# A change to a kernel

A Trainium2 kernel in raw Bass. Each change is traced through the code before it is run; then its result is given, and at the end why.

## The inputs

The reference program's inputs, by name, type and shape:

~~~text
x: float32 [4, 256, 256]
fside_BxS2xS2_0: float32 [4, 256, 256]
ctx_1024: float32 [4, 256, 128]
L0_attn_Wq: float32 [256, 256]
L0_attn_Wk: float32 [256, 256]
L0_attn_Wv: float32 [256, 256]
L0_attn_Wo: float32 [256, 256]
L0_ffn_w_gate: float32 [256, 1024]
L0_ffn_w_up: float32 [256, 1024]
L0_ffn_w_down: float32 [1024, 256]
L1_attn_norm_w: float32 [256]
L1_attn_W_skip: float32 [512, 256]
L1_attn_W_in: float32 [512, 256]
L1_attn_conv_w: float32 [512, 1, 4]
L1_attn_conv_b: float32 [512]
L1_attn_W_d1: float32 [128, 512]
L1_attn_W_d2: float32 [512, 128]
L1_attn_b_d2: float32 [512]
L1_attn_W_Bm: float32 [16, 512]
L1_attn_W_Cm: float32 [16, 512]
L1_attn_A_log: float32 [512, 16]
L1_attn_W_D: float32 [512]
L1_attn_W_out: float32 [256, 512]
L1_xattn_Wq: float32 [128, 128]
L1_xattn_bq: float32 [128]
L1_xattn_Wk: float32 [128, 128]
L1_xattn_bk: float32 [128]
L1_ffn_router_weight: float32 [32, 256]
L1_ffn_w_gate: float32 [32, 256, 96]
L1_ffn_w_up: float32 [32, 256, 96]
L1_ffn_w_down: float32 [32, 96, 256]
L1_ffn_sw_gate: float32 [256, 512]
L1_ffn_sw_up: float32 [256, 512]
L1_ffn_sw_down: float32 [512, 256]
L1_ffn_sgate_w: float32 [256, 1]
~~~

## The kernel

This version passes the check below. Parts that the changes do not touch are left out, as marked.

~~~python
from contextlib import ExitStack, contextmanager
import numpy as np
import concourse.bass as bass
from concourse import mybir
F32 = mybir.dt.float32
BF16 = mybir.dt.bfloat16
F32R = mybir.dt.float32r
ALU = mybir.AluOpType
ACT = mybir.ActivationFunctionType
AX = mybir.AxisListType
P = 128
B, S, D = 4, 256, 256
TT = S // P
# ... lines 14 to 19 left out
EI, NS, R, KC = 512, 16, 128, 4
KE = EI // P
# ... lines 22 to 32 left out
NQ = 4
# ... lines 34 to 39 left out
    def __init__(self, sem, per, lanes=1):
        self.sem, self.steps, self.per = sem, per, per * lanes
    def credit(self, eng, passes=1):
        eng.sem_inc(self.sem, passes * self.per)
    def now(self, eng, i, k, lane=0):
        eng.wait_ge(self.sem, (i + 1) * self.per + lane * self.steps + k + 1)
    def before(self, eng, i, k, lane=0):
# ... lines 47 to 51 left out
def buffers(ctx, nc):
    def sb(name, shape, dt=F32):
        return ctx.enter_context(nc.sbuf_tensor(name, shape, dt))
    def ps(name, banks=1):
        return ctx.enter_context(nc.psum_tensor(name, [P, 512 * banks], F32))
# ... lines 57 to 64 left out
        for sem in self.stale:
# ... lines 66 to 68 left out
        for sem in self.cleared:
            self.nc.release_semaphore(sem)
        self.cleared, self.stale, self.used = [], self.stale + self.used, []
class Norm:
    def __init__(self, ctx, nc):
        sb, _ = buffers(ctx, nc)
        self.nc, self.sems = nc, Semaphores(nc)
        self.X = sb("X", [P, B, TT, D])
# ... lines 77 to 83 left out
        self.half = sb("plus_half", [P, B * TT])
# ... lines 85 to 87 left out
        self.ident = sb("identity", [P, P])
        self.ones = sb("ones", [P, P])
        sem = lambda n: nc.alloc_semaphore(n)
# ... lines 91 to 99 left out
    def statistics(self, eng, r, b):
        with fresh_addresses(self.nc):
            for h in range(TT):
                eng.bn_stats(self.stats[:, b * TT + h, :], self.X[:, b, h, :]).then_inc(self.stats_ready, 1)
    def vector(self, eng, r, beside=None):
# ... lines 105 to 119 left out
    def gpsimd(self, eng, r):
# ... lines 121 to 123 left out
        eng.tensor_scalar(self.ve[:, :], self.mv[:, :, 1], EPS_LN, None, ALU.add).then_inc(self.ve_ready, 1)
# ... lines 125 to 129 left out
    def tensor(self, eng, r, banks, src=None, ready=None, per=1):
# ... lines 131 to 145 left out
    def scalar(self, eng, r, banks, scale=None, after=None):
# ... lines 147 to 158 left out
def split_product(eng, out, terms, start=True, stop=True):
    parts = [(a, b) for sh, sl, mh, ml in terms for a, b in ((sh, mh), (sh, ml), (sl, mh))]
    for s, (a, b) in enumerate(parts):
        mm = eng.matmul(out, a, b, start=(start and s == 0), stop=(stop and s == len(parts) - 1), skip_group_check=True)
    return mm
class SplitX:
    def __init__(self, nm, sb, name):
        self.nm = nm
        self.high, self.low = (sb(f"{name}_x_{n}", [P, KD, T], F32R) for n in ("high", "low"))
        self.high_ready, self.low_ready = (nm.sems.new(f"{name}_x_{n}_ready") for n in ("high", "low"))
    def half(self, k, i):
        return tuple(x[:, k, i * HALF:(i + 1) * HALF] for x in (self.high, self.low))
    def scalar(self, eng, r, b):
        if b % 2:
            at = slice((b - 1) * S, (b + 1) * S)
            eng.wait_ge(self.nm.xnT_ready, r * B + b + 1)
            eng.activation(self.high[:, :, at], self.nm.xnT[:, :, at], ACT.Copy).then_inc(self.high_ready, 1)
# ... lines 176 to 193 left out
    sb, _ = buffers(ctx, nc)
    return {n: (sb(n, shape), nc.alloc_semaphore(f"{n}_loaded")) for n, shape in shapes}
def load_weights(eng, w, dram):
    for name, (tile, sem) in w.items():
        eng.dma_start(tile[(slice(None),) * len(tile.shape)], dram[name]).then_inc(sem, 16)
def attention(nc, nm, w, split, dram):
    with ExitStack() as ctx:
        sb, ps = buffers(ctx, nc)
# ... lines 202 to 210 left out
        rows = sb("a_neg_max_rows", [P, 2, S], F32R)
# ... lines 212 to 219 left out
        sem = lambda n: nm.sems.new(n)
        wq_scaled, masks_in, v_ones, zeroed, ones_r = (sem(f"a_{n}") for n in ("wq_scaled", "masks_in", "v_ones", "zeroed", "ones_r"))
        w_high, w_low = ({e: sem(f"a_{e}_{n}") for e in ("wq", "wk")} for n in ("high", "low"))
        pj_ps, high_r, part_r, v_ps, v_sb, s_ps, mx_r, nt_ps, row_r, t_ps, ex_r = (
            sem(f"a_{n}") for n in ("proj_ps", "high_r", "part_r", "v_ps", "v_sb", "scores_ps", "max_r", "max_ps", "rows_r",
# ... lines 225 to 245 left out
        def _(eng):
            for b in range(B):
                eng.dma_start(nm.X[:, b, :, :], dram["x"][b]).then_inc(nm.x_loaded[b], 16)
# ... lines 249 to 251 left out
        def _(eng):
            nm.sems.clear_stale(eng)
            eng.memset(nm.mhalf[:, :], -0.5).then_inc(nm.consts, 1)
            eng.memset(nm.half[:, :], 0.5).then_inc(nm.consts, 1)
            eng.memset(nm.ones[:, :], 1.0).then_inc(nm.consts, 1)
            eng.memset(nm.ident[:, :], 0.0).then_inc(nm.consts, 1)
# ... lines 258 to 284 left out
        def _(eng):
# ... lines 286 to 300 left out
            def scores(step, pair):
                b, g = step // G, step % G
                eng.wait_ge(part_r, 4 * b + 2 * (g // 2) + 2)
# ... lines 304 to 312 left out
            def turn_max(step):
# ... lines 314 to 316 left out
                else:
                    eng.wait_ge(part_r, 2)
# ... lines 319 to 336 left out
            def values(step):
# ... lines 338 to 341 left out
                else:
                    eng.wait_ge(part_r, 3)
# ... lines 344 to 355 left out
            def turn_out(b):
                eng.wait_ge(nrm_r, G * b + G)
                if b < B - 1:
                    eng.wait_ge(part_r, 4 * (b + 1) + 4 if b == B - 2 else 4 * (b + 2) + 2)
# ... lines 360 to 366 left out
            def project_out(b):
                eng.wait_ge(xo_sb, b + 1)
                if b < B - 2:
                    eng.wait_ge(part_r, 4 * (b + 2) + 3)
# ... lines 371 to 386 left out
            eng.wait_ge(part_r, 1)
# ... lines 388 to 390 left out
            eng.wait_ge(part_r, 4)
            eng.wait_ge(x.low_ready, 2)
            eng.wait_ge(w["wo"][1], 16)
            for step in range(STEPS):
# ... lines 395 to 400 left out
                if b + 1 < B:
                    if g == 0:
                        eng.wait_ge(v_sb, b + 1)
                        eng.wait_ge(part_r, 4 * (b + 1))
                    elif g == 1:
                        eng.wait_ge(v_sb, b + 2)
                    elif g == 2:
                        eng.wait_ge(part_r, 4 * (b + 1) + 2)
                        if b:
                            eng.wait_ge(xo_sb, b)
                    else:
                        eng.wait_ge(part_r, 4 * (b + 1) + 3)
# ... lines 413 to 420 left out
                if g == 0 and b + 1 < B:
                    eng.wait_ge(part_r, 4 * (b + 1) + 1)
# ... lines 423 to 434 left out
        def _(eng):
# ... lines 436 to 439 left out
            def parts(b, n):
                i = 4 * b + n
                eng.wait_ge(high_r, i + 1)
                at = slice(n // 2 * 2, n // 2 * 2 + 2)
                bank = bank_of(b, n)[:, :].rearrange("p (a t) -> p a t", a=2)
                if n % 2 == 0:
                    tile = Q[:, b % 2, at, :]
                    eng.scalar_tensor_tensor(tile, tile.bitcast(F32), masks[:, 0:1], bank, ALU.mult, ALU.add).then_inc(part_r, 1)
                else:
                    eng.tensor_tensor(KL[:, b % 2, at, :], bank, KH[:, b % 2, at, :].bitcast(F32), ALU.subtract).then_inc(part_r, 1)
# ... lines 450 to 473 left out
            def add(b):
                eng.wait_ge(o_ps, b + 1)
                eng.tensor_tensor(nm.X[:, b, :, :], nm.X[:, b, :, :],
                                  PJ[:, :].rearrange("p (h f) -> p h f", h=TT), ALU.add).then_inc(x_added, 1)
                eng.wait_ge(x_added, b + 1)
                nm.statistics(eng, 1, b)
            def weight_amax(b):
# ... lines 481 to 483 left out
                for at, channels in ((slice(0, 2), w["fsT"][0][:, b, :, :]), (slice(2, 3), w["ctxT"][0][:, b, :])):
                    eng.tensor_reduce(w_amax[:, b, at], channels, AX.X, ALU.max, apply_absolute_value=True).then_inc(w_amax_r, 1)
# ... lines 486 to 513 left out
        def _(eng):
            wq, loaded = w["wq"]
            eng.wait_ge(loaded, 16)
            eng.activation(wq[:, :, :], wq[:, :, :], ACT.Copy, scale=HD ** -0.5).then_inc(wq_scaled, 1)
            eng.wait_ge(wq_scaled, 1)
            for name in ("wq", "wk"):
                eng.wait_ge(w[name][1], 16)
                for k in range(KD):
                    eng.activation(twice(wide[name][0], k), once(name, k), ACT.Copy).then_inc(w_high[name], 1)
            eng.wait_ge(nm.consts, 5)
            eng.activation(ones[:, :], nm.ones[:, :], ACT.Copy).then_inc(ones_r, 1)
            nm.scalar(eng, 0, ST, after=x.scalar)
            def high(b, n):
# ... lines 527 to 530 left out
                eng.activation((Q, KH)[n % 2][:, b % 2, n // 2 * 2:n // 2 * 2 + 2, :],
                               bank_of(b, n)[:, :].rearrange("p (a t) -> p a t", a=2), ACT.Copy).then_inc(high_r, 1)
            def keep_v(b):
# ... lines 534 to 536 left out
                eng.activation(V1[:, b % 2, :, :, 0:HD], PJ[:, :].rearrange("p (h n c) -> p h n c", h=TT, c=HD),
                               ACT.Copy).then_inc(v_sb, 1)
            def max_rows(step):
# ... lines 540 to 542 left out
                eng.activation(rows[:, step % 2, :], NT[:, 0:S], ACT.Copy).then_inc(row_r, 1)
# ... lines 544 to 549 left out
            def keep_outT(step):
# ... lines 551 to 553 left out
                eng.activation(aT[:, :], M[:, 0:S], ACT.Copy).then_inc(aT_r, 1)
            def keep_xoT(b):
# ... lines 556 to 558 left out
                eng.activation(xoT[:, :, :], PJ[:, :].rearrange("p (k t) -> p k t", k=KD), ACT.Copy).then_inc(xo_sb, 1)
# ... lines 560 to 582 left out
def quantised(nc, nm, w, dram):
    with ExitStack() as ctx:
        sb, ps = buffers(ctx, nc)
# ... lines 586 to 619 left out
        def _(eng):
            nm.gpsimd(eng, 1)
            for l in lanes:
                rt_r.of(eng, l, 0)
                eng.tensor_tensor(root[:, l, :], ratio[:, l, :], nm.half[:, 0:2], ALU.pow).then_inc(root_r.sem, 1)
            for l in lanes:
                rt2_r.of(eng, l, 0)
                eng.tensor_tensor(root2[:, l, :], ratio2[:, l, :], nm.half[:, 0:1], ALU.pow).then_inc(root2_r.sem, 1)
# ... lines 628 to 684 left out
        def _(eng):
            nm.scalar(eng, 1, K[0])
            nm.load_table(eng, ACT.Silu)
            for l in lanes:
# ... lines 689 to 692 left out
                for k in range(KD):
                    eng.activation(OP[:, l, 2 + k, :], fsT[:, l, k, :], ACT.Copy, scale=s1[:, l, k:k + 1]).then_inc(op_r.sem, 1)
            for l in lanes:
# ... lines 696 to 700 left out
                for r in range(2):
                    eng.activation(diag[:, l, r, :], nm.ident[:, :], ACT.Copy, scale=sc[:, l, r:r + 1]).then_inc(dg_r.sem, 1)
            for l in lanes:
                for o in range(2):
                    tb_r.of(eng, l, o)
                    eng.activation(QT[:, l, 2 * o:2 * o + 2, :], K[l][o][:, :].rearrange("p (k t) -> p k t", k=2),
                                   ACT.Copy, bias=-MAGIC).then_inc(qt_r.sem, 1)
            for l in lanes:
                xsr_r.of(eng, l, 0)
                eng.activation(XS[:, l, :], K[l][0][:, 0:S], ACT.Copy).then_inc(xs_r.sem, 1)
# ... lines 711 to 713 left out
            for l in lanes:
                rs2_r.of(eng, l, 0)
                tp_r.of(eng, l, 1)
                eng.activation(OP2[:, l, 0, :], aa[:, l, :], ACT.Copy, scale=rs2[:, l, 0:1]).then_inc(op2_r.sem, 1)
                eng.activation(OP2[:, l, 1, :], ctxT[:, l, :], ACT.Copy, scale=s2[:, l, 0:1]).then_inc(op2_r.sem, 1)
            for l in lanes:
# ... lines 720 to 725 left out
                for r in range(2):
                    eng.activation(diag2[:, l, r, :], nm.ident[:, :], ACT.Copy, scale=sc2[:, l, 2 + r:3 + r]).then_inc(dg2_r.sem, 1)
# ... lines 728 to 731 left out
            for l in lanes:
                wsr_r.of(eng, l, 0)
                ud_r.of(eng, l, 0)
                eng.activation(WS[:, l, :], K[l][0][:, 0:S], ACT.Copy).then_inc(ws_r.sem, 1)
        @block.vector
        def _(eng):
# ... lines 738 to 753 left out
            for l in lanes:
                for o in range(2):
                    tp_r.of(eng, l, o)
                    eng.tensor_reduce(ra[:, l, 2 * o:2 * o + 2], K[l][o][:, :].rearrange("p (r f) -> p r f", r=2),
                                      AX.X, ALU.max, apply_absolute_value=True).then_inc(ra_r.sem, 1)
# ... lines 759 to 772 left out
            for l in lanes:
# ... lines 774 to 777 left out
                eng.tensor_reduce(am2[:, l, :], aa[:, l, :], AX.X, ALU.max, apply_absolute_value=True).then_inc(am2_r.sem, 1)
# ... lines 779 to 799 left out
            for l in lanes:
                yy_r.of(eng, l, 0)
                ws_r.of(eng, l, 0)
                for h in range(TT):
                    eng.scalar_tensor_tensor(yd[:, l, h, :], K[l][1][:, h * D:(h + 1) * D], sc2[:, l, h:h + 1], WS[:, l, :],
                                             ALU.mult, ALU.mult).then_inc(y_r.sem, 1)
                y_r.of(eng, l, 1)
                eng.tensor_tensor(nm.X[:, l, :, :], nm.X[:, l, :, :], yd[:, l, :, :], ALU.add).then_inc(x_r.sem, 1)
                x_r.of(eng, l, 0)
                nm.statistics(eng, 2, l)
def sparse(nc, nm, w, dram):
    with ExitStack() as ctx:
        sb, ps = buffers(ctx, nc)
# ... lines 813 to 820 left out
        NB = 3
# ... lines 822 to 840 left out
        def _(eng):
            nm.tensor(eng, 2, OUT)
            def gates(q, j):
                u, at = 4 * q + j, (4 * (q % 2) + j) * P
                if u >= NB:
                    eng.wait_ge(sg_r, u - NB + 1)
                    eng.wait_ge(h_r, u - NB + 1)
                for bank, name, c in ((GP[u % NB], "f_gate", g_ps), (UP[u % NB], "f_up", u_ps)):
                    split_product(eng, bank[:, :], [
                        (w[name + "_high"][:, k, at:at + P], w[name + "_low"][:, k, at:at + P],
                         *x.half(k, q // 2)) for k in range(KD)]).then_inc(c, 1)
            def downs(q):
                for j in range(4):
# ... lines 854 to 859 left out
                    for t in range(NT):
                        rows = slice(t * P, (t + 1) * P)
# ... lines 862 to 873 left out
        def _(eng):
            nm.scalar(eng, 2, OUT, after=x.scalar)
            def highs(q):
                for j in range(4):
# ... lines 878 to 880 left out
                    eng.activation(HH[:, q % 2, j, :], HS[:, j, :], ACT.Copy).then_inc(hh_r, 1)
            for q in range(STEPS):
                for j in range(4):
# ... lines 884 to 887 left out
                    eng.activation(SG[:, u % 2, :], GP[u % NB][:, :], ACT.Silu).then_inc(sg_r, 1)
# ... lines 889 to 896 left out
        def _(eng):
# ... lines 898 to 904 left out
            def add(i):
                eng.wait_ge(o_ps, 2 * i + 2)
                for n in range(2):
                    b = 2 * i + n
                    eng.tensor_tensor(nm.X[:, b, :, :], nm.X[:, b, :, :], OUT[n][:, :].rearrange("p (h f) -> p h f", h=TT),
                                      ALU.add).then_inc(x_added, 1)
# ... lines 911 to 914 left out
            for q in range(STEPS):
                for j in range(4):
# ... lines 917 to 921 left out
                    eng.tensor_tensor(H[:, j, :], SG[:, u % 2, :], UP[u % NB][:, :], ALU.mult).then_inc(h_r, 1)
# ... lines 923 to 927 left out
                for j, (a, b) in enumerate(((0, 2), (5, 3), (2, 5), (4, 3))):
                    eng.tensor_tensor(W1[:, j, :], C[:, a, :], C[:, b, :], ALU.add).then_inc(w1_r, 1)
                for j, (a, b, op) in enumerate(((W1[:, 0, :], C[:, 4, :], ALU.add), (W1[:, 1, :], C[:, 0, :], ALU.subtract),
                                                (C[:, 1, :], W1[:, 2, :], ALU.subtract), (W1[:, 3, :], C[:, 1, :], ALU.add))):
# ... lines 932 to 939 left out
            add(1)
            statistics(1)
def scan_inputs(nc, nm, w, dram, keep):
    with ExitStack() as ctx:
        sb, ps = buffers(ctx, nc)
        NT = B * TT
        sq, ss, ms, rms = (sb(f"m_{n}", [P, NT]) for n in ("rstd_sq", "mean_sq", "mean_sq_eps", "rms"))
        XR = sb("m_xr", [P, B, TT, D])
# ... lines 948 to 962 left out
        IN, SK = [ps(f"m_in{n}") for n in range(2)], [ps(f"m_skip{n}") for n in range(2)]
        D2 = [ps(f"m_d2_{n}") for n in range(2)]
        D1, BC = ps("m_d1_ps"), ps("m_bc_ps")
        sem = lambda n: nm.sems.new(n)
# ... lines 967 to 976 left out
        def half(t, e, i):
# ... lines 978 to 981 left out
        def _(eng):
            for i in range(2):
                bc_r.now(eng, i, 0)
                at = slice(i * HALF, (i + 1) * HALF)
                eng.dma_start(keep.c_dram[:, at], bc[NS:2 * NS, at]).then_inc(bc_out, 16)
                eng.wait_ge(bc_out, 16 * (i + 1))
                if i == 0:
                    for m in range(2):
                        keep.load_c(eng, m)
        @block.gpsimd
        def _(eng):
# ... lines 993 to 999 left out
            eng.tensor_scalar(ms[:, :], ss[:, :], EPS_LN, None, ALU.add).then_inc(ms_ready, 1)
# ... lines 1001 to 1008 left out
            eng.tensor_tensor(nm.X[:, :, :, :], nm.X[:, :, :, :], nm.XN[:, :, :, :], ALU.add)
            nm.sems.clear_stale(eng)
        @block.tensor
        def _(eng):
# ... lines 1013 to 1018 left out
            with eng.Fori(0, 2) as i:
                eng.wait_ge(x.low_ready, i + 1)
                for e in range(KE):
                    for bank, name, out_c, used in ((IN[e % 2], "m_in", in_ps, cin_r), (SK[e % 2], "m_skip", sk_ps, gt_r)):
                        (used.now(eng, i, e - 2) if e >= 2 else used.before(eng, i, e + 2))
                        cols = slice(e * P, (e + 1) * P)
                        split_product(eng, bank[:, :], [
                            (w_high[name][:, k, cols], w_low[name][:, k, cols], half(x.high, k, i), half(x.low, k, i))
                            for k in range(KD)]).then_inc(out_c.sem, 1)
            with eng.Fori(0, 2) as i:
                d1_r.before(eng, i, 0)
                for e in range(KE):
                    x2_r.now(eng, i, e)
                    mm = eng.matmul(D1[:, :], w["m_d1"][0][:, e, :], half(keep.x2, e, i), start=(e == 0), stop=(e == KE - 1))
                mm.then_inc(d1_ps.sem, 1)
                bt_r.before(eng, i, 1)
                for e in range(KE):
                    with fresh_addresses(nc):
                        mm = eng.matmul(BC[0:2 * NS, :], w["m_bc"][0][:, e, :], half(keep.x2, e, i), start=(e == 0),
# ... lines 1038 to 1052 left out
                for k in range(2 * NBLK):
                    mm = eng.transpose(BC[:, k * NS:(k + 1) * NS],
                                       b_parts[:, k, :, :].bitcast(F32).rearrange("p g t -> p (g t)"), nm.ident[0:NS, 0:NS])
                mm.then_inc(bt_ps.sem, 1)
        @block.scalar
        def _(eng):
# ... lines 1059 to 1061 left out
            eng.activation(keep.A[:, :], a_log, ACT.Exp).then_inc(a_ready, 1)
            for e in range(KE):
                eng.activation(keep.skip[:, e, :], nm.ident[:, :], ACT.Copy, scale=w_d[:, e:e + 1])
            eng.wait_ge(w["m_wide"][1], 16)
            for n, name in enumerate(("m_in", "m_skip")):
                eng.activation(w_high[name][:, :, :], w["m_wide"][0][:, n, :, :], ACT.Copy).then_inc(w_high_ready, 1)
            nm.scalar(eng, 3, D2, norm_w, after=x.scalar)
            nm.load_table(eng, ACT.Silu)
            with eng.Fori(0, 2) as i:
                for e in range(KE):
                    in_ps.now(eng, i, e)
                    (cv_r.now(eng, i, e - 2) if e >= 2 else cv_r.before(eng, i, e + 2))
                    eng.activation(cin[:, e % 2, :, KC - 1:], IN[e % 2][:, :].rearrange("p (b t) -> p b t", b=2),
                                   ACT.Copy).then_inc(cin_r.sem, 1)
                    sk_ps.now(eng, i, e)
                    eng.activation(half(keep.gate, e, i), SK[e % 2][:, :], ACT.Silu).then_inc(gt_r.sem, 1)
                    if e:
                        cv_r.now(eng, i, e - 1)
                        eng.activation(half(keep.x2, e - 1, i), cv[:, (e - 1) % 2, :, :].rearrange("p b t -> p (b t)"),
                                       ACT.Silu, bias=conv_b[:, e - 1:e]).then_inc(x2_r.sem, 1)
                cv_r.now(eng, i, KE - 1)
                eng.activation(half(keep.x2, KE - 1, i), cv[:, (KE - 1) % 2, :, :].rearrange("p b t -> p (b t)"),
                               ACT.Silu, bias=conv_b[:, KE - 1:KE]).then_inc(x2_r.sem, 1)
            with eng.Fori(0, 2) as i:
                d1_ps.now(eng, i, 0)
                d2_ps.before(eng, i, 3)
                eng.activation(d1[:, :], D1[:, :], ACT.Copy).then_inc(d1_r.sem, 1)
                bc_ps.now(eng, i, 0)
                eng.activation(bc[:, bass.ds(i * HALF, HALF)], BC[0:2 * NS, :], ACT.Copy).then_inc(bc_r.sem, 1)
                bc_r.now(eng, i, 0)
                bt_ps.before(eng, i, 0)
                with fresh_addresses(nc):
                    eng.activation(b_parts[:, :, 0, :], b_rows(i), ACT.Copy).then_inc(bh_r.sem, 1)
# ... lines 1095 to 1106 left out
                for n in range(2):
                    turned = BC[:, n * NBLK * NS:(n + 1) * NBLK * NS].rearrange("p (k q n) -> p q k n", k=NBLK, q=NQ)
                    with fresh_addresses(nc):
                        eng.activation(keep.bT[:, bass.ds(2 * i + n, 1), :, :, :].rearrange("p a q k n -> p (a q) k n"), turned,
                                       ACT.Copy).then_inc(bt_r.sem, 1)
        @block.vector
        def _(eng):
# ... lines 1114 to 1125 left out
            eng.tensor_scalar(keep.A[:, :], keep.A[:, :], -1.0, None, ALU.mult).then_inc(a_ready, 1)
            def relu_z(i, e):
                d2_ps.now(eng, i, e)
                az_r.now(eng, i, e)
                eng.tensor_scalar(half(keep.delta, e, i), D2[e % 2][:, :], b_d2[:, e:e + 1], 0.0, ALU.add, ALU.max)\
                   .then_inc(rz_r.sem, 1)
            def delta(i, e):
                lz_r.now(eng, i, e)
                rz_r.now(eng, i, e)
                eng.tensor_tensor(half(keep.delta, e, i), half(keep.delta, e, i), lz[:, e % 2, :], ALU.add).then_inc(dl_r.sem, 1)
            with eng.Fori(0, 2) as i:
                for e in range(KE):
# ... lines 1138 to 1141 left out
                    for q in range(1, KC):
                        tap_r.now(eng, i, 3 * e + q - 1)
                        eng.scalar_tensor_tensor(cv[:, e % 2, :, :], cin[:, e % 2, :, q:q + S],
                                                 conv_w[:, e * KC + q:e * KC + q + 1], cv[:, e % 2, :, :],
                                                 ALU.mult, ALU.add).then_inc((cv_r if q == KC - 1 else tap_r).sem, 1)
# ... lines 1147 to 1155 left out
class Keep:
    def __init__(self, ctx, nc, w):
        sb, _ = buffers(ctx, nc)
        self.x2, self.gate = sb("m_x2T", [P, KE, T]), sb("m_gateT", [P, KE, T])
        self.delta = sb("m_deltaT", [P, KE, T])
        self.A = sb("m_A", [P, KE * NS])
        self.skip = sb("m_skip_diag", [P, KE, P])
        n = NS // NQ
        rows = sb("m_C", [P, 2, 2, n, S])
        third = w["m_wide"][0][:, :, :, :].rearrange("p a k e -> p (a k e)").rearrange("p (q n t) -> p q n t", q=2, n=n)
        self.C = [rows[:, 0, :, :, :], rows[:, 1, :, :, :], third]
        self.bT = sb("m_bT", [P, B, NQ, NBLK, n])
        self.c_in = [nc.alloc_semaphore(f"m_c_in{i}") for i in range(3)]
        self.c_dram = nc.dram_tensor("c_scratch", (NS, T), F32, kind="Internal").ap()
    def load_c(self, eng, m):
        n, b, half = NS // NQ, m // 2, m % 2
        rows = self.c_dram[2 * half * n:2 * (half + 1) * n, b * S:(b + 1) * S].rearrange("(q n) t -> q n t", q=2)
        eng.dma_start(self.C[m % 3], rows[None, :, :, :].to_broadcast((P, 2, n, S))).then_inc(self.c_in[m % 3], 16)
def scan(nc, nm, w, dram, keep):
    with ExitStack() as ctx:
        sb, ps = buffers(ctx, nc)
        NN = NS // NQ
        UNITS, SLOTS, PAIRS = B * KE * NQ, B * KE, B * KE * NQ // 2
        NB, ND, LAG, AHEAD = 6, 3, 5, 3
        dec = sb("m_decay", [P, ND, NN, S])
        hb = sb("m_h", [P, NB, NN, S])
        M = sb("m_b_diag", [P, 2, NQ, NBLK, TB * NN], F32R)
        ST = sb("m_dxT", [P, KE, NBLK, 2, P], F32R)
        comb = sb("m_comb", [P, TB])
        room = nm.XN[:, :, :, :].rearrange("p b h f -> p (b h f)")
        dx = room[:, 0:2 * S].rearrange("p (r t) -> p r t", r=2)
# ... lines 1187 to 1198 stand in the diff
        @block.sync
        def _(eng):
            eng.dma_start(comb[:, :], dram["comb"]).then_inc(comb_in, 16)
            keep.load_c(eng, 2)
            for m in range(3, 2 * B):
                b, half = (m - 3) // 2, (m - 3) % 2
                eng.wait_ge(p_r, (b * KE + KE - 1) * 2 + half + 1)
                keep.load_c(eng, m)
        @block.scalar
        def _(eng):
            def repeat(p):
                eng.wait_ge(dx_r, p + 1)
                if p >= 2:
                    eng.wait_ge(tp_r, p - 1)
                eng.activation(twice[:, p % 2, :, :, :],
                               dx[:, p % 2, :].rearrange("p (k t) -> p k t", t=TB)[:, :, None, :].to_broadcast((P, NBLK, 2, TB)),
                               ACT.Copy).then_inc(twice_r, 1)
            def high(p):
                eng.wait_ge(tp_r, p + 1)
                if p >= KE:
                    eng.wait_ge(u_r, NQ * (p - KE) + NQ)
                eng.activation(ST[:, p % KE, :, 0, :], TP[:, :].rearrange("p (k e) -> p k e", k=NBLK), ACT.Copy).then_inc(high_r, 1)
            def decays(k):
                b, e, q = at(k)
                if k >= ND:
                    eng.wait_ge(h_r, k - ND + 1)
                for n in range(NN):
# ... lines 1226 to 1231 stand in the diff
            decays(0)
            repeat(2)
            high(1)
            decays(1)
            high(2)
            decays(2)
            for k in range(3, UNITS):
                slot, q = (k - 3) // NQ, (k - 3) % NQ
                if q == 0 and slot + AHEAD < SLOTS:
                    repeat(slot + AHEAD)
# ... lines 1242 to 1247 stand in the diff
                b, e = p // KE, p % KE
                at_b = slice(b * S, (b + 1) * S)
                if p >= 2:
                    eng.wait_ge(twice_r, p - 1)
                eng.tensor_tensor(dx[:, p % 2, :], keep.delta[:, e, at_b], keep.x2[:, e, at_b], ALU.mult).then_inc(dx_r, 1)
            def diagonals(b, half):
                if b >= 2:
                    eng.wait_ge(u_r, (b - 2) * KE * NQ + (KE - 1) * NQ + 2 * half + 2)
                n = 2 * NBLK
                values = keep.bT[:, b, 2 * half:2 * half + 2, :, :].rearrange("p q k n -> p (q k) n")
                eng.tensor_tensor(M[:, b % 2, 2 * half:2 * half + 2, :, :].rearrange("p q k (t n) -> p (q k) t n", n=NN),
                                  values[:, :, None, :].to_broadcast((P, n, TB, NN)),
                                  comb[:, None, :, None].to_broadcast((P, n, TB, NN)), ALU.mult).then_inc(m_r, 1)
            product(0)
            product(1)
            eng.wait_ge(comb_in, 16)
            diagonals(0, 0)
            product(2)
            diagonals(0, 1)
            product(3)
            for j in range(PAIRS):
                b, e, q = at(2 * j)
                m = 2 * b + q // 2
                eng.wait_ge(h_r, 2 * j + 2)
                if e == 0:
                    eng.wait_ge(keep.c_in[m % 3], 16 * (m // 3) + 16)
                at_h = slice(2 * j % NB, 2 * j % NB + 2)
                eng.tensor_tensor(hb[:, at_h, :, :], hb[:, at_h, :, :], keep.C[m % 3], ALU.mult).then_inc(p_r, 1)
                if q == 0 and j // 2 + 4 < SLOTS:
                    product(j // 2 + 4)
                if b + 1 < B and j % 8 in (2, 4):
                    diagonals(b + 1, j % 8 // 2 - 1)
            nm.sems.clear_stale(eng)
        @block.vector
        def _(eng):
            def low(p):
                eng.wait_ge(high_r, p + 1)
                eng.tensor_tensor(ST[:, p % KE, :, 1, :], TP[:, :].rearrange("p (k e) -> p k e", k=NBLK),
# ... lines 1286 to 1300 stand in the diff
                eng.wait_ge(u_r, k + 1)
                if k >= NB:
                    eng.wait_ge(y_r, (k - NB) // 2 + 1)
                inputs = U[k % 2][:, :].rearrange("p (t n) -> p n t", n=NN)
                for n in range(NN):
                    h = eng.tensor_tensor_scan(hb[:, k % NB, n, :], dec[:, k % ND, n, :], inputs[:, n, :], 0.0, ALU.mult, ALU.add)
                h.then_inc(h_r, 1)
            for p in range(AHEAD):
                low(p)
            for k in range(UNITS):
                slot, q = k // NQ, k % NQ
                scans(k)
                if q == 3 and slot + AHEAD < SLOTS:
# ... lines 1314 to 1328 stand in the diff
            eng.wait_ge(w["m_out"][1], 16)
            def turn(p):
                eng.wait_ge(twice_r, p + 1)
                if p:
                    eng.wait_ge(low_r, p)
                for k in range(NBLK):
                    mm = eng.transpose(TP[:, k * P:(k + 1) * P], twice[:, p % 2, k, :, :].rearrange("p g t -> p (g t)"),
                                       nm.ident[:, :])
                mm.then_inc(tp_r, 1)
            def inputs(k):
                b, e, q = at(k)
                if k >= 2:
                    eng.wait_ge(h_r, k - 1)
                if q == 0:
                    eng.wait_ge(low_r, k // NQ + 1)
                if e == 0 and q % 2 == 0:
                    eng.wait_ge(m_r, 2 * b + q // 2 + 1)
                for t in range(NBLK):
                    for a in range(2):
                        mm = eng.matmul(U[k % 2][:, t * TB * NN:(t + 1) * TB * NN], ST[:, e, t, a, :], M[:, b % 2, q, t, :],
                                        start=(a == 0), stop=(a == 1))
# ... lines 1350 to 1375 stand in the diff
                slot, q = k // NQ, k % NQ
                inputs(k)
                if q == 1 and slot + AHEAD < SLOTS:
# ... lines 1379 to 1389 stand in the diff
        scan_inputs(nc, nm, w, dram, keep)
        nm.sems.next_phase()
        scan(nc, nm, w, dram, keep)
def context_attention(nc, nm, w, dram):
    with ExitStack() as ctx:
        sb, ps = buffers(ctx, nc)
        qkT = sb("c_qkT", [P, B, 2, S])
        nmax, sums, rs = sb("c_neg_max", [P, B, TT]), sb("c_sums", [P, B, TT]), sb("c_rsums", [P, B, TT])
        E, AN = sb("c_exp", [P, B, TT, S]), sb("c_probs", [P, B, TT, S])
        AT = sb("c_probsT", [P, B, KD, S])
        BANK = [ps(f"c_bank{b}") for b in range(B)]
        LN = [ps(f"c_ln{n}") for n in range(2)]
        q_ps, e_ps, t_ps, o_ps, qk_sb, ex, at_sb, mx, rs_r, an_r, x_added = (
            nm.sems.new(f"c_{n}") for n in ("qk_ps", "energy_ps", "turned_ps", "out_ps", "qk_sb", "exp", "probsT", "max",
                                            "rsums", "probs", "x_added"))
        qk = w["x_qk"][0]
        block = ctx.enter_context(nc.Block())
        @block.gpsimd
        def _(eng):
            nm.gpsimd(eng, 4)
            nm.sems.clear_stale(eng)
        @block.tensor
        def _(eng):
# ... lines 1413 to 1426 left out
            for b in range(B):
                eng.wait_ge(an_r, TT * (b + 1))
                for h in range(TT):
                    for k in range(KD):
                        mm = eng.transpose(BANK[b][:, k * S + h * P:k * S + (h + 1) * P], AN[:, b, h, k * P:(k + 1) * P],
                                           nm.ident[:, :])
# ... lines 1433 to 1443 left out
        def _(eng):
# ... lines 1445 to 1455 left out
            for b in range(B):
                eng.wait_ge(t_ps, b + 1)
                eng.activation(AT[:, b, :, :], BANK[b][:, :].rearrange("p (k t) -> p k t", k=KD), ACT.Copy).then_inc(at_sb, 1)
        @block.vector
        def _(eng):
            def maxima():
                for b in range(B):
                    eng.wait_ge(e_ps, b + 1)
                    eng.tensor_reduce(nmax[:, b, :], BANK[b][:, :].rearrange("p (h t) -> p h t", h=TT), AX.X, ALU.max,
# ... lines 1465 to 1472 left out
            for b in range(B):
                eng.wait_ge(o_ps, b + 1)
                eng.tensor_tensor(nm.X[:, b, :, :], nm.X[:, b, :, :], BANK[b][:, :].rearrange("p (h f) -> p h f", h=TT),
                                  ALU.add).then_inc(x_added, 1)
                eng.wait_ge(x_added, b + 1)
                nm.statistics(eng, 5, b)
def experts(nc, nm, w, dram, out):
    with ExitStack() as ctx:
        sb, ps = buffers(ctx, nc)
# ... lines 1482 to 1496 left out
        GP, UP = [ps(f"e_gate{n}") for n in range(2)], [ps(f"e_up{n}") for n in range(2)]
        OUT = [ps(f"e_out{n}") for n in range(4)]
        sem = lambda n: nm.sems.new(n)
# ... lines 1500 to 1523 left out
        def _(eng):
# ... lines 1525 to 1543 left out
            for b in range(B):
                eng.wait_ge(done, b + 1)
                eng.dma_start(out[b].rearrange("(h p) f -> p h f", p=P), nm.X[:, b, :, :]).then_inc(stored, 16)
# ... lines 1547 to 1565 left out
        def _(eng):
# ... lines 1567 to 1577 left out
            def turn_shares():
                eng.wait_ge(sh_r, 2)
                for t in range(NT):
                    mm = eng.transpose(OUT[2 + t // 4][0:NR, (t % 4) * P:(t % 4 + 1) * P], SH[:, t, :], nm.ident[:, :])
                mm.then_inc(sht_ps, 1)
            def down(r, h, ready, start=False, stop=False):
                ready()
                at = slice(2 * KD * P, None)
                for t in range(HT):
                    n = h * HT + t
                    rows = slice(t * P, (t + 1) * P)
                    mm = split_product(eng, OUT[n // 2][:, (n % 2) * D:(n % 2 + 1) * D],
                                       [(AH[:, h, rows], AL[:, h, rows], WH[:, r, at], WL[:, r, at])],
                                       start=(start and n % 2 == 0), stop=stop)
                mm.then_inc(dn.sem, 1)
            def chunks(i, slots, first, last):
                for u in range(2 * slots):
# ... lines 1595 to 1603 left out
                    for bank, at, cnt in ((GP[h], 0, g_ps), (UP[h], KD * P, u_ps)):
                        cols = lambda k: slice(at + k * P, at + (k + 1) * P)
                        split_product(eng, bank[:, :], [(WH[:, r, cols(k)], WL[:, r, cols(k)], *x.half(k, h))
# ... lines 1607 to 1619 left out
        def _(eng):
            for c in act:
                c.credit(eng)
            def high_weights(i, r, first):
# ... lines 1624 to 1628 left out
                eng.activation(WH[:, r % RING, :], W[:, r % RING, :], ACT.Copy).then_inc(wh_r.sem, 1)
# ... lines 1630 to 1637 left out
            for n in range(2):
                eng.wait_ge(sht_ps, 1)
                eng.activation(SHT[:, n * HALF:(n + 1) * HALF], OUT[2 + n][0:NR, :], ACT.Copy).then_inc(sht_r, 1)
            def high(i, u, ac, free):
                ac()
                free()
                eng.activation(AH[:, u % 2, :], AC[:, u % 2, :], ACT.Copy).then_inc(ah_r.sem, 1)
# ... lines 1645 to 1659 left out
        def _(eng):
# ... lines 1661 to 1676 left out
            eng.tensor_reduce(nmax[:, :], lg[:, :, 0:NX], AX.X, ALU.max, negate=True).then_inc(nmx_r, 1)
# ... lines 1678 to 1688 left out
            eng.tensor_reduce(tot[:, :], SH0[:, :, :], AX.X, ALU.add).then_inc(tot_r, 1)
# ... lines 1690 to 1713 left out
            for b in range(B):
                dn.now(eng, LAST, b // 2)
                eng.tensor_tensor(nm.X[:, b, :, :], nm.X[:, b, :, :], OUT[b][:, :].rearrange("p (h f) -> p h f", h=TT),
                                  ALU.add).then_inc(done, 1)
def build(nc, dram, out, upto=99):
    with ExitStack() as ctx:
        nm = Norm(ctx, nc)
# ... lines 1721 to 1739 left out
def layout(i):
# ... lines 1741 to 1765 left out
        "m_out": tiles(i["L1_attn_W_out"].T),
# ... lines 1767 to 1773 left out
    gate = experts(i["L1_ffn_w_gate"], i["L1_ffn_sw_gate"])
# ... lines 1775 to 1791 left out
~~~

## The check

Each version is built for the chip and then run in the instruction-level simulator with its race detector on. The run must end, and the outputs must be finite and agree with the reference within bounds. A version can fail by a data race, a semaphore race, a deadlock, NaN or inf, wrong values, a read of memory that it has not written, or a refusal by the build. The simulator fills memory that was never written with NaN and refuses most reads of bytes that still belong to an earlier tile.

## Change 1, to the kernel above

~~~diff
--- before.py
+++ after.py
@@ -1187,12 +1187,15 @@
         twice = room[:, 2 * S:6 * S].rearrange("p (r k g t) -> p r k g t", r=2, k=NBLK, g=2)
         yT = nm.xnT[:, :, :].rearrange("p r (e t) -> p r e t", e=KE)
         U = [ps(f"m_u{n}", 2) for n in range(2)]
-        Y = [ps(f"m_y_ps{n}") for n in range(2)]
-        O, TP = ps("m_out_ps"), ps("m_dxT_ps")
+        YS, YO, TP = ps("m_y_parts", 2), ps("m_y_out"), ps("m_dxT_ps")
+        y_parts = sb("m_y_parts_sb", [P, 2, 2, S])
+        swap = sb("m_swap", [P, P])
+        Y, O = YO[:, 0:S], YO[:, S:2 * S]
         sem = lambda n: nm.sems.new(n)
         dec_r, u_r, h_r, p_r, y_r, m_r = (sem(f"m_{n}_r") for n in ("decay", "u", "h", "p", "y", "diag"))
         dx_r, twice_r, high_r, low_r, tp_r = (sem(f"m_{n}") for n in ("dx_r", "dx_twice", "dxT_high", "dxT_low", "dxT_ps_r"))
         yT_r, o_r, x_r, comb_in = (sem(f"m_{n}") for n in ("yT_r", "o_r", "x_r", "comb_in"))
+        part_r, whole_r, swapped = (sem(f"m_{n}") for n in ("y_part_r", "y_whole_r", "y_swap_r"))
         block = ctx.enter_context(nc.Block())
         def at(k):
             return k // (KE * NQ), k // NQ % KE, k % NQ
@@ -1226,6 +1229,16 @@
                     s = e * NS + q * NN + n
                     a = eng.activation(dec[:, k % ND, n, :], keep.delta[:, e, b * S:(b + 1) * S], ACT.Exp, scale=keep.A[:, s:s + 1])
                 a.then_inc(dec_r, 1)
+            def parts(slot):
+                eng.wait_ge(y_r, 2 * slot + 2)
+                if slot >= 2:
+                    eng.wait_ge(whole_r, slot - 1)
+                half = slice(slot % 2 * S, (slot % 2 + 1) * S)
+                eng.activation(y_parts[:, slot % 2, :, :], YS[:, :].rearrange("p (n t) -> p n t", n=2)[:, :, half],
+                               ACT.Copy).then_inc(part_r, 1)
+            for n in range(2):
+                op = eng.activation(swap[:, n * P // 2:(n + 1) * P // 2], nm.ident[:, (1 - n) * P // 2:(2 - n) * P // 2], ACT.Copy)
+            op.then_inc(swapped, 1)
             repeat(0)
             repeat(1)
             high(0)
@@ -1242,6 +1255,10 @@
                 if q == 2 and slot + AHEAD < SLOTS:
                     high(slot + AHEAD)
                 decays(k)
+                if k % NQ == 3 and k // NQ >= 2:
+                    parts(k // NQ - 2)
+            parts(SLOTS - 2)
+            parts(SLOTS - 1)
         @block.gpsimd
         def _(eng):
             def product(p):
@@ -1286,15 +1303,14 @@
                                   ST[:, p % KE, :, 0, :].bitcast(F32), ALU.subtract).then_inc(low_r, 1)
             def gated(slot):
                 b, e = slot // KE, slot % KE
-                eng.wait_ge(y_r, 2 * slot + 2)
+                eng.wait_ge(whole_r, slot + 1)
                 if e == 0 and b >= 2:
-                    eng.wait_ge(o_r, b - 1)
-                eng.tensor_tensor(yT[:, b % 2, e, :], Y[e % 2][:, 0:S], keep.gate[:, e, b * S:(b + 1) * S],
+                    eng.wait_ge(o_r, TT * (b - 1))
+                eng.tensor_tensor(yT[:, b % 2, e, :], Y, keep.gate[:, e, b * S:(b + 1) * S],
                                   ALU.mult).then_inc(yT_r, 1)
-            def add(b):
-                eng.wait_ge(o_r, b + 1)
-                eng.tensor_tensor(nm.X[:, b, :, :], nm.X[:, b, :, :], O[:, :].rearrange("p (h f) -> p h f", h=TT),
-                                  ALU.add).then_inc(x_r, 1)
+            def add(b, h):
+                eng.wait_ge(o_r, TT * b + h + 1)
+                eng.tensor_tensor(nm.X[:, b, h, :], nm.X[:, b, h, :], O, ALU.add).then_inc(x_r, 1)
             def scans(k):
                 b, e, q = at(k)
                 eng.wait_ge(dec_r, k + 1)
@@ -1314,15 +1330,16 @@
                     low(slot + AHEAD)
                 if q == 1 and slot >= 2:
                     gated(slot - 2)
-                if q == 0 and slot >= KE + 2 and slot % KE == 2:
-                    add(slot // KE - 1)
+                if q == 0 and slot >= KE + 2 and slot % KE >= 2:
+                    add(slot // KE - 1, slot % KE - 2)
             gated(SLOTS - 2)
             gated(SLOTS - 1)
             for b in range(B - 1):
-                eng.wait_ge(x_r, b + 1)
+                eng.wait_ge(x_r, TT * (b + 1))
                 nm.statistics(eng, 4, b)
-            add(B - 1)
-            eng.wait_ge(x_r, B)
+            for h in range(TT):
+                add(B - 1, h)
+            eng.wait_ge(x_r, TT * B)
             nm.statistics(eng, 4, B - 1)
         @block.tensor
         def _(eng):
@@ -1350,26 +1367,37 @@
                 mm.then_inc(u_r, 1)
             def sums(j):
                 b, e, q = at(2 * j)
-                slot = b * KE + e
-                if q == 0:
-                    if slot >= 2:
-                        eng.wait_ge(yT_r, slot - 1)
-                    eng.matmul(Y[e % 2][:, 0:S], keep.skip[:, e, :], keep.x2[:, e, b * S:(b + 1) * S], start=True, stop=False)
+                half = slice(e % 2 * S, (e % 2 + 1) * S)
+                if q == 0 and b * KE + e >= 2:
+                    eng.wait_ge(part_r, b * KE + e - 1)
                 eng.wait_ge(p_r, j + 1)
                 for m in range(2):
                     for n in range(NN):
-                        mm = eng.matmul(Y[e % 2][:, 0:S], nm.ident[:, :], hb[:, (2 * j + m) % NB, n, :],
-                                        start=False, stop=(q + m == NQ - 1 and n == NN - 1))
+                        for r in range(2):
+                            rows = slice(64 * r, 64 * (r + 1))
+                            out = slice(64 * ((r + n) % 2), 64 * ((r + n) % 2 + 1))
+                            mm = eng.matmul(YS[out, n % 2 * 512:(n % 2 + 1) * 512][:, half], nm.ident[rows, rows],
+                                            hb[rows, (2 * j + m) % NB, n, :], start=(q + m == 0 and n < 2),
+                                            stop=(q + m == NQ - 1 and n >= NN - 2), skip_group_check=True)
                 mm.then_inc(y_r, 1)
-            def out_product(b):
-                eng.wait_ge(yT_r, KE * b + KE)
-                if b:
-                    eng.wait_ge(x_r, b)
-                for h in range(TT):
-                    for e in range(KE):
-                        mm = eng.matmul(O[:, h * D:(h + 1) * D], yT[:, b % 2, e, h * P:(h + 1) * P], w["m_out"][0][:, e, :],
-                                        start=(e == 0), stop=(e == KE - 1))
+            def whole(slot):
+                b, e = slot // KE, slot % KE
+                if slot:
+                    eng.wait_ge(yT_r, slot)
+                eng.matmul(Y, keep.skip[:, e, :], keep.x2[:, e, b * S:(b + 1) * S], start=True, stop=False)
+                eng.wait_ge(part_r, slot + 1)
+                eng.matmul(Y, nm.ident[:, :], y_parts[:, slot % 2, 0, :], start=False, stop=False)
+                eng.matmul(Y, swap[:, :], y_parts[:, slot % 2, 1, :], start=False, stop=True).then_inc(whole_r, 1)
+            def out_product(b, h):
+                if h == 0:
+                    eng.wait_ge(yT_r, KE * b + KE)
+                if TT * b + h:
+                    eng.wait_ge(x_r, TT * b + h)
+                for e in range(KE):
+                    mm = eng.matmul(O, yT[:, b % 2, e, h * P:(h + 1) * P], w["m_out"][0][:, e, :],
+                                    start=(e == 0), stop=(e == KE - 1))
                 mm.then_inc(o_r, 1)
+            eng.wait_ge(swapped, 1)
             for p in range(AHEAD):
                 turn(p)
             for k in range(UNITS):
@@ -1379,11 +1407,16 @@
                     turn(slot + AHEAD)
                 if k >= LAG and (k - LAG) % 2 == 0:
                     sums((k - LAG) // 2)
-                if q == 2 and slot >= KE + 1 and slot % KE == 1:
-                    out_product(slot // KE - 1)
+                if q == 0 and slot >= 2:
+                    whole(slot - 2)
+                if q == 2 and slot >= KE + 1 and slot % KE in (1, 2):
+                    out_product(slot // KE - 1, slot % KE - 1)
+            whole(SLOTS - 2)
             sums(PAIRS - 2)
             sums(PAIRS - 1)
-            out_product(B - 1)
+            whole(SLOTS - 1)
+            for h in range(TT):
+                out_product(B - 1, h)
 def selective_scan(nc, nm, w, dram):
     with ExitStack() as ctx:
         keep = Keep(ctx, nc, w)
~~~

### Trace

1. The diff in order.
 - Allocation: `Y`×2, `O`, `TP` become `YS` (2 banks), `YO` (1), `TP` (1). `Y` is `YO[:, 0:S]` and `O` is `YO[:, S:2 * S]`. New SBUF tensors are `y_parts` and `swap`; new semaphores are `part_r`, `whole_r`, `swapped`.
 - Scalar: `parts(slot)` copies `YS` to `y_parts`; the `swap` build; calls at `k % NQ == 3` and two at the end.
 - Vector: `gated` waits `whole_r`; `add(b, h)` per half; new `o_r`/`x_r` counts.
 - Tensor: `sums` in 64-row tiles into `YS`; new `whole`; `out_product(b, h)`; a wait on `swapped`; new call places.

2. Space. PSUM is U 4 + `YS` 2 + `YO` 1 + `TP` 1 = 8 banks, the same total as before. SBUF grows by 4096 + 512 bytes per partition; the total cannot be formed from the printed lines.

3. `swap`. For n=0 columns 0:64 take ident columns 64:128; for n=1 columns 64:128 take 0:64. `then_inc(swapped, 1)` is on the second copy only. ScalarE's queue is strict FIFO and tensor waits `swapped` at the start. The next ScalarE work does not touch `swap`, and the first `whole` also waits for `parts`, far later on that queue. Every column is written before it is read.

4. Do the tiles of `sums` give the right sum? For r=0, n even: rows 0:64 go to partitions 0:64 of bank 0. For r=1, n even: rows 64:128 go to 64:128 of bank 0. For n odd the halves cross into bank 1. `whole` adds part 0 through `ident` and part 1 through `swap`, whose output row c takes row (c+64)%128. The crossing is undone exactly.

5. Flags in `YS`. `start=(q + m == 0 and n < 2)` fires once for each bank and each 64-partition half. The Trainium skill's PSUM page says a first matmul clears bits over the bank in the quadrants written. n=0 clears bank 0's lower half, then its upper; n=1 clears bank 1's. The other column half holds the previous slot's finished sum, whose data stays. Accumulation is sound.

6. Can two row tiles meet in one bank × quadrant? Bank 0 lower is always r=0, bank 0 upper r=1, bank 1 upper r=0, bank 1 lower r=1. Each quadrant keeps a single row tile.

7. Does ScalarE read `YS` while the tensor queue writes its other half? `sums(2s-2)` of slot s-1 is issued at k=2j+5=4s+1. `whole(s-2)` at k=4s stands before it and waits `part_r >= s-1`, so `parts(s-2)` has finished. For s=2: `whole(0)` at k=8, `sums(2)` at k=9. At the end `whole(14)` precedes `sums(30)`. In the other direction, `parts(s-2)` waits `y_r >= 2s-2`, and `sums(2s-3)` at k=4s-1 is the last issue before it. These banks are never shared in time.

8. Could that wait hang? At k=8 `inputs(8)` is issued, then `whole(0)` waits for `parts(0)`, which follows `decays(11)`. That needs `h_r >= 9`, hence `scans(8)`. `scans(8)` needs `u_r` 9 (issued), `dec_r` 9, and `y_r >= 2`, met by `sums(1)` at k=7. `decays(8)` needs `h_r` 6. `high(4)` at ScalarE k=9 needs `tp_r` 5, and `turn(4)` was issued at k=5. A middle slot s repeats this: `decays(4s+3)` needs `h_r` 4s+1, and `inputs(4s)` precedes `whole(s-2)`. No cycle.

9. The tail. `parts(14)` needs `y_r` 30; `sums(29)` is issued at k=63. `whole(14)` needs `yT_r` 14, from `gated(13)` at k=61. `sums(30)` needs `part_r` 14. `parts(15)` needs `y_r` 32 and `whole_r` 14. `out_product(3, 0)` needs `yT_r` 16 and `x_r` 6; `add(2, 1)` ran at slot 15. `out_product(3, 1)` needs `x_r` 7, from `add(3, 0)`. It ends.

10. Reuse of buffers. `y_parts[slot % 2]` is overwritten after `whole_r >= slot - 1`, so after `whole(slot-2)`. The `yT` half b%2 is overwritten after `o_r >= TT * (b - 1)`, which includes both halves of batch b-2. `O` is rewritten after `x_r >= TT * b + h`, so after the preceding add. As byte ranges these are ordered.

11. Now `YO`, where Y and O share one bank. A start by either clears the other's bits, but each group is issued contiguously, so no open sum is broken. Are VectorE's reads apart from the other half's matmuls? `out_product(b, 0)` waits `yT_r >= 4b+4`, while the last `whole` issued is `whole(4b+3)`, already read by `gated`. That one is safe.

12. `out_product(b, 1)`, b=0, slot 6, k=26. `whole(4)` was issued at k=24, and `gated(4)` reads Y at VectorE's k=25, after `scans(25)`. `out_product(0, 1)` skips the `yT_r` wait, as h=1, and waits only `x_r >= 1`, that is `add(0, 0)`, done after `scans(24)`. Does another wait order it after `gated(4)`? `inputs(26)` waits `h_r >= 25`, which is `scans(24)`. `sums(10)` at k=25 waits `p_r` 11, which needs `h_r` 22. `turn(9)` waits `low_r` 9, from `low(8)` at k=23. Nothing covers `gated(4)`. The matmul into O can run while VectorE reads Y in the same bank and quadrants.

13. A second pair. `add(0, 0)` reads O after `scans(24)`. `whole(4)` at k=24 waits `yT_r >= 4` for its first matmul and `part_r >= 5` for the rest; `part_r` 5 follows `decays(27)`, which needs only `h_r` 25. Neither wait includes `x_r`, so `whole(4)` and `add(0, 0)` are also unordered. Likewise `add(0, 1)` at slot 7 against `whole(5)`. The pattern returns for b=1 and b=2.

14. The Trainium skill's PSUM page says a TensorE write beside a VectorE access to one bank × quadrant is a collision even at disjoint columns, and asks for guarding by bank, not by address. The old layout held Y and O in separate banks, so sharing `YO` brings in the hazard. Whether the run shows it rests on bank granularity in the race detection, since the bytes themselves are disjoint.

15. Weighing. Arithmetic, flags, counts and progress hold, and `YS` is ordered by `part_r`. The fault that stands is the unordered use of `YO` by `out_product(b, 1)`/`gated` and `whole`/`add`. It would be met around slot 6 as a PSUM bank conflict. The forecast is a data race, with doubt about whether disjoint columns are reported.

Verdict before the run: it fails with a data race (chance of passing: 33 in 100).

### Result

The version failed with a data race.

~~~text
PsumBankConflict: PSUM bank conflict (core 0): DVE READ(m_y_out) and the earlier PE WRITE(m_y_out) both use PSUM bank 6, partitions 0-31, and nothing orders them: the earlier instruction is PE instruction #2205 and engine DVE is only synchronized with PE instructions through #2204.
Prior Instruction I-6288 :  PE Matmult wait:S[m_yT_r]>=4 out=[dt.float32@m_y_out_set:[[512, 128], [1, 256]]] in=[dt.float32@m_x2T_set+256:[[4096, 128], [1, 256]], dt.float32@m_skip_diag_set:[[512, 128], [1, 128]]] start_tensor_calc=True stop_tensor_calc=False tile_size=(128, 128) tile_position=(0, 0) 
Current Instruction I-5459 : DVE TensorTensor wait:S[m_o_r]>=1 out=[dt.float32@X_set:[[2048, 128], [1, 256]]] in=[dt.float32@X_set:[[2048, 128], [1, 256]], dt.float32@m_y_out_set+256:[[512, 128], [1, 256]]] op=AluOpType.add  update:S[m_x_r]++1
~~~

## Trying a fix

Step 13 found this pair: PE #2205, `whole(4)`'s first matmul under `yT_r` 4, against `add(0, 0)` under `o_r` 1, bank 6. `whole` must wait `x_r` for the preceding add. Step 12's pair likewise needs `yT_r` before `out_product(b, 1)`.

~~~diff
--- before.py
+++ after.py
@@ -1385,4 +1385,6 @@
                 if slot:
                     eng.wait_ge(yT_r, slot)
+                if b and e < TT:
+                    eng.wait_ge(x_r, TT * (b - 1) + e + 1)
                 eng.matmul(Y, keep.skip[:, e, :], keep.x2[:, e, b * S:(b + 1) * S], start=True, stop=False)
                 eng.wait_ge(part_r, slot + 1)
@@ -1390,6 +1392,5 @@
                 eng.matmul(Y, swap[:, :], y_parts[:, slot % 2, 1, :], start=False, stop=True).then_inc(whole_r, 1)
             def out_product(b, h):
-                if h == 0:
-                    eng.wait_ge(yT_r, KE * b + KE)
+                eng.wait_ge(yT_r, min(KE * b + KE + h, SLOTS))
                 if TT * b + h:
                     eng.wait_ge(x_r, TT * b + h)
~~~

Tensor and VectorE now alternate on `YO`: `whole(3)`, `gated(3)`, `out_product(0, 0)`, `add(0, 0)`, `whole(4)`, `gated(4)`, and so on. The risk is a deadlock. `whole(4)` waits for `add(0, 0)` behind `scans(24)`, whose `inputs(24)` is already issued; `out_product(0, 1)` waits for `gated(4)` behind `scans(25)`. Later batches repeat this, and the minimum caps the last count at 16. No space is added; a hidden fault later in the kernel remains possible. Chance of passing: 90 in 100.

The patched version passed the check.

The patched version passed the check; it was not run on a chip. The patch cures the fault: each product into `YO` now waits for the VectorE read before it. It gives up the overlap of `whole` with the preceding `add`, and of `out_product(b, 1)` with `gated`, which one bank does not allow. The two hunks ran together, so neither is proven alone.

## Why change 1 failed

The deciding rule is the bank-and-partition conflict that the message states, and the Trainium skill's PSUM page, titled "PSUM — Partial Sum Buffer", agrees: a TensorE write beside a VectorE read in one bank × quadrant collides even at disjoint columns. Before the change `Y` and `O` had banks of their own, and that protected these lines. A chip could raise `PSUM_COLLISION` and return wrong data (not run).

The trace in hindsight. The forecast was right, and steps 12 to 14 decided it. The message names step 13's pair. The doubt in steps 14 and 15, whether disjoint columns are reported, is settled: the check works by bank and partitions. Step 12's pair, `out_product(0, 1)` against `gated(4)`, is not in the message and was not shown by a run of its own, but the code left it unordered; the patched version orders it by `yT_r`. Step 2 left the space total open; the build reached simulation.

To carry over. When a change packs two PSUM tensors that had separate banks into one, list every access to either tensor by TensorE, ScalarE and VectorE, reads and writes alike. Then find an order, direct or through other waits, between each two accesses of different engines that share a 32-partition quadrant; disjoint columns do not separate them.
